# A change to a kernel

A Trainium2 kernel in Tile for eight cores. Each change is traced through the code before it is run; then its result is given, and at the end why.

## The inputs

From the reference program:

~~~python
kernel_name = 'mk_flamingo_gated_d1_seqx_r4_4d35fd'
~~~

The reference program's inputs, by name, type and shape, before any split over the cores:

~~~text
x: bfloat16 [16, 128, 512]
ctx_2048: bfloat16 [16, 128, 512]
g_xattn: bfloat16 [1]
g_ffn: bfloat16 [1]
L0_ffn_w_router: bfloat16 [512, 16]
L0_ffn_w_gate: bfloat16 [16, 512, 256]
L0_ffn_w_up: bfloat16 [16, 512, 256]
L0_ffn_w_down: bfloat16 [16, 256, 512]
L0_ffn_w_sh_gate: bfloat16 [512, 1408]
L0_ffn_w_sh_up: bfloat16 [512, 1408]
L0_ffn_w_sh_down: bfloat16 [1408, 512]
L0_ffn_w_sh_expert_gate: bfloat16 [512, 1]
~~~

## The kernel

This version passes the check below. Parts that the changes do not touch are left out, as marked.

~~~python
import concourse.bass as bass
import concourse.tile as tile
from concourse import mybir
from concourse.libnrt import PhysicalAddress, get_dma_mask_from_physical, logical_to_physical_core_id
from concourse.masks import make_identity
BF = mybir.dt.bfloat16
F32 = mybir.dt.float32
I32 = mybir.dt.int32
ALU = mybir.AluOpType
ACT = mybir.ActivationFunctionType
GROUP = [list(range(8))]
NB, P, M = 2, 128, 512
E, F, SF = 16, 256, 1408
KT = 4
NSF = SF // 128
EPS = 1e-5
HM = 256
C = 96
NT = E * C // 128
ORDER = [4 * q + k for q in range(E // 4) for k in (3, 0, 1, 2)]
SAFE = 72.0
T = NB * P
MAGIC = 0x5F3759DF - (2 << 23)
def input_shard_spec():
    ax = ("core_a", "core_b", "hbm")
    return {"x": (ax, None, None), "ctx_2048": (ax, None, None)}
def kernel(tc, ins, outs):
    nc = tc.nc
    out = outs[0]
    mult, add, sub = ALU.mult, ALU.add, ALU.subtract
    with (
        tc.sbuf_pool(name="wts", bufs=1) as wp,
        tc.sbuf_pool(name="cst", bufs=1) as cp,
        tc.sbuf_pool(name="work", bufs=2) as kp,
        tc.psum_pool(name="ps", bufs=1) as pp,
        tc.manual_schedule(engines={mybir.EngineType.PE}),
    ):
        cnt = [0]
        def flat(ap):
            return ap.rearrange("p o m -> p (o m)")
        def bank(i, shape, dt=F32):
            cnt[0] += 1
            return pp.tile(shape, dt, name=f"bk{cnt[0]}", offset=2048 * i)
        xa = cp.tile([P, NB, M], BF, name="xa")
        x_sb = [xa[:, b] for b in range(NB)]
        c_sb = [cp.tile([P, M], BF, name=f"c{b}") for b in range(NB)]
        gates = cp.tile([P, 2], BF, name="gates")
        wr = cp.tile([P, KT, 17], BF, name="wr")
        for b in range(NB):
            nc.sync.dma_start(out=x_sb[b], in_=ins["x"][b])
            nc.scalar.dma_start(out=c_sb[b][:], in_=ins["ctx_2048"][b])
            nc.sync.dma_start(out=gates[:, b:b + 1], in_=ins[("g_xattn", "g_ffn")[b]].rearrange("(o k) -> o k", o=1).broadcast_to([P, 1]))
        nc.sync.dma_start(out=wr[:, :, 0:16], in_=ins["L0_ffn_w_router"].rearrange("(k p) e -> p k e", p=P))
        nc.sync.dma_start(out=wr[:, :, 16:17], in_=ins["L0_ffn_w_sh_expert_gate"].rearrange("(k p) e -> p k e", p=P),
                          allow_slow_non_contiguous=True)
        wsgu = wp.tile([P, 2, KT, SF], BF, name="wsgu", tag="wsgu")
        wsd = wp.tile([P, NSF, M], BF, name="wsd")
        def load_sh(t):
            nc.sync.dma_start(out=t[:, 0], in_=ins["L0_ffn_w_sh_gate"].rearrange("(k p) f -> p k f", p=P))
            nc.sync.dma_start(out=t[:, 1], in_=ins["L0_ffn_w_sh_up"].rearrange("(k p) f -> p k f", p=P))
        load_sh(wsgu)
        nc.sync.dma_start(out=wsd[:], in_=ins["L0_ffn_w_sh_down"].rearrange("(k p) f -> p k f", p=P))
        wg = wp.tile([P, E, KT, F], BF, name="wg")
        wu = wp.tile([P, E, KT, F], BF, name="wu")
        wd = wp.tile([P, E, 2, M], BF, name="wd")
        for e in ORDER:
            nc.sync.dma_start(out=wg[:, e], in_=ins["L0_ffn_w_gate"][e].rearrange("(k p) f -> p k f", p=P))
            nc.sync.dma_start(out=wu[:, e], in_=ins["L0_ffn_w_up"][e].rearrange("(k p) f -> p k f", p=P))
            nc.sync.dma_start(out=wd[:, e], in_=ins["L0_ffn_w_down"][e].rearrange("(k p) f -> p k f", p=P))
        xna = cp.tile([P, NB, M], BF, name="xna")
        wz = kp.tile([P, 32], F32, name="wz", tag="tt", bufs=1)
        nc.vector.memset(wz[:], 0.0)
        def keep_warm(bk, *ns):
            wps = bank(bk, [32, 16, 32])
            for n in ns:
                nc.tensor.matmul(wps[:, 0:n], lhsT=wz[:], rhs=wz[:].unsqueeze(1).broadcast_to([P, n, 32]), start=True, stop=True)
        keep_warm(7, 16, 16, 6)
        warm = cp.tile([P, 1], F32, name="warm")
        nc.vector.memset(warm[:], 0.0)
        nc.scalar.activation(warm[:], warm[:], ACT.Tanh)
        pidx = cp.tile([P, 1], I32, name="pidx")
        nc.gpsimd.iota(pidx[:], [[0, 1]], base=0, channel_multiplier=1)
        pbit = cp.tile([P, 1], I32, name="pbit")
        nc.vector.tensor_scalar(pbit[:], pidx[:], 16, None, op0=ALU.bitwise_and)
        masks = cp.tile([P, 2], F32, name="masks")
# ... lines 86 to 88 left out
        nhalf = cp.tile([P, 1], F32, name="nhalf")
        nc.gpsimd.memset(nhalf[:], -0.5)
        onea = cp.tile([P, 2, 32], BF, name="onea")
        ones = [onea[:, p] for p in range(2)]
        vta = cp.tile([P, 2, NB, KT, 4, 32], BF, name="vta")
        vt = [[vta[:, p, b] for p in range(2)] for b in range(NB)]
        ident = cp.tile([P, P], BF, name="ident")
        make_identity(nc, ident[:])
        for p in range(2):
            nc.gpsimd.memset(ones[p], 0.0)
# ... lines 99 to 101 left out
        tg = cp.tile([P, 2], F32, name="tg")
        tgh = cp.tile([P, 1], F32, name="tgh")
        pows = []
        def with_eps(st):
            return nc.vector.tensor_scalar(st[:, 2:6:3], st[:, 2:6:3], EPS * M / 2, None, op0=add)
        def rsqrt(var, tag):
            rs = kp.tile([P, 1], F32, name="rs" + tag)
            pows.append(nc.gpsimd.tensor_tensor(rs[:], var, nhalf[:], op=ALU.pow))
            return rs
        qa = cp.tile([P, NB, M], BF, name="qa")
        q = [qa[:, b] for b in range(NB)]
        kma = cp.tile([P, 2, NB, M], BF, name="kma")
        km = [[kma[:, p, b] for p in range(2)] for b in range(NB)]
        kone = [None]
        def behind(inst, other):
            tc.add_manual_dep(inst.ins, other.ins.name,
                              mybir.DependencyInfo(mybir.DependencyClass.NoSync, mybir.DependencyReason.DATA),
                              reason="order of the queue")
        def prep(b):
            st = kp.tile([P, 2, 6], F32, name="sta")
# ... lines 122 to 125 left out
            mv = kp.tile([P, 2], F32, name="mva")
# ... lines 127 to 140 left out
        def vprep(b):
            tp = bank(7, [P, KT, 4, 32], BF)
            for n in range(KT):
                nc.tensor.transpose(tp[:, n].rearrange("p a b -> p (a b)"), c_sb[b][:, n * P:(n + 1) * P], ident[:])
            for p in range(2):
                lead[0] = nc.vector.tensor_copy(vt[b][p][:, :, :, 16 * p:16 * p + 16], tp[:, :, :, 16 * p:16 * p + 16])
                behind(lead[0], kone[0])
        x1a = cp.tile([P, NB, M], F32, name="x1a")
        x1 = [x1a[:, b] for b in range(NB)]
        xn = [xna[:, b] for b in range(NB)]
        xnT = cp.tile([P, KT, T], BF, name="xnT")
        sta = cp.tile([P, NB, 2, 6], F32, name="sta2")
        ok = cp.tile([1, 1], I32, name="ok")
        okf = cp.tile([1, 1], F32, name="okf")
        hblk = cp.tile([P, 8], BF, name="hblk")
        bq = cp.tile([P, NB, 2], F32, name="bq")
        def bounds(b):
            for j, t in enumerate((q[b], c_sb[b][:])):
                behind(nc.vector.tensor_reduce(bq[:, b, j:j + 1], t, axis=mybir.AxisListType.X, op=ALU.max,
                                               apply_absolute_value=True), kone[0])
        def decide(bk):
            pr = kp.tile([P, NB], BF, name="bpr")
            nc.vector.scalar_tensor_tensor(pr[:], bq[:, :, 0], 0.25, bq[:, :, 1], op0=mult, op1=mult)
            ps = bank(bk, [1, NB, 8])
            for b in range(NB):
                nc.tensor.matmul(ps[:, b], lhsT=pr[:, b:b + 1], rhs=hblk[:], start=True, stop=True)
            mx = kp.tile([1, 1], F32, name="bmx")
            nc.vector.tensor_reduce(mx[:], ps[:].rearrange("p a b -> p (a b)"), axis=mybir.AxisListType.X, op=ALU.max)
            nc.vector.tensor_scalar(okf[:], mx[:], SAFE, None, op0=ALU.is_le)
            nc.vector.tensor_copy(ok[:], okf[:])
# ... lines 171 to 173 left out
        def emit_s(pr):
# ... lines 175 to 184 left out
            for gp in range(2):
                pt = kp.tile([P, 2, M], BF, name="pt", tag="pt", bufs=4)[:]
# ... lines 187 to 190 left out
        ab = {}
        def emit_pv(pr, pts):
            b, h, p, npair = pr
            if p == 0 and npair == 0:
# ... lines 195 to 204 left out
        def post_half(b, h):
            cols = slice(h * HM, (h + 1) * HM)
            return post_core([ab[0][:, k] for k in range(2)], x_sb[b][:, cols], x1[b][:, cols], sta[:, b, h], h == 0, b == NB - 1 and h == 1, b == 1 and h == 0, 1 + (b == 1 and h == 1))
        def post_core(acc, xc, x1c, stc, lo, last, split=False, n=1):
            if last:
                o, sm = acc
            else:
                sb = kp.tile([P, 2, HM], F32, name="sb", tag="sb", bufs=1)
# ... lines 213 to 217 left out
            tt = kp.tile([P, HM], F32, name="tt", tag="tt", bufs=1)
            for c in cs:
                nc.vector.transpose(tt[:, c], sm[:, c])
            rc = kp.tile([P, 8, 2], F32, name="rc")
            for k in bs:
                nc.vector.reciprocal(rc[:, k], tt[:].rearrange("p (b s r) -> p b s r", b=8, s=2)[:, k, :, 0])
            r2 = kp.tile([P, 8, 2, 16], F32, name="r2", tag="r2", bufs=1)
            for k in bs:
                nc.vector.tensor_scalar(r2[:, k], rc[:, k].unsqueeze(3).broadcast_to([P, nb, 2, 16]), tg[:, 0:1], None, op0=mult)
            def rest():
                rr = kp.tile([P, HM], F32, name="rr", tag="tt", bufs=1)
                tr = [nc.vector.transpose(rr[:, c], r2[:, k].rearrange("p b s r -> p (b s r)")) for c, k in zip(cs, bs)]
                if n == 2:
                    on = kp.tile([P, 2, HM], F32, name="on", tag="sb", bufs=1)[:, 0]
                else:
                    on = kp.tile([P, HM], F32, name="on", tag="r2", bufs=1)[:]
                for c in cs:
                    nc.vector.tensor_tensor(on[:, c], o[:, c], rr[:, c], op=mult)
                for c in cs:
                    nc.vector.tensor_tensor(x1c[:, c], on[:, c], xc[:, c], op=add)
                nc.vector.bn_stats(stc, x1c)
                if lo and not split:
                    with_eps(stc)
                return tr[0]
            return rest if split else rest()
        done = {}
        def post_norm(b):
            done[b] = norm_core(sta[:, b], x1[b], xn[b], 1 + b)
        def norm_core(st, x1b, xnb, n=1):
            mv = kp.tile([P, 2], F32, name="mvf")
            aggr = nc.vector.bn_aggr(mv[:], st)
            rs = rsqrt(mv[:, 1:2], "f")
            for c in [slice(i * M // n, (i + 1) * M // n) for i in range(n)]:
                last = nc.vector.tensor_scalar(xnb[:, c], x1b[:, c], mv[:, 0:1], rs[:], op0=sub, op1=mult)
            return aggr, last
        def post_tr(b, *bk):
            return tr_core([xn[b][:, k * P:(k + 1) * P] for k in range(KT)], xnT[:, :, b * P:(b + 1) * P], *bk)
        def tr_core(xk, xt, *bks):
            n = KT // len(bks)
            for i, bk in enumerate(bks):
                tp = bank(bk, [P, n, P], BF)
                for k in range(n):
                    nc.tensor.transpose(tp[:, k], xk[n * i + k], ident[:])
                move = nc.vector.tensor_copy if i == len(bks) - 1 else nc.scalar.copy
                last = move(xt[:, n * i:n * i + n], tp[:])
            return last
        comba = cp.tile([P, NB, E], BF, name="comba")
        comb = [comba[:, b] for b in range(NB)]
        msk = [cp.tile([P, E], BF, name=f"msk{b}") for b in range(NB)]
        pma = cp.tile([P, NB, E], BF, name="pma")
        pms = [pma[:, b] for b in range(NB)]
        good = cp.tile([1, 1], I32, name="good")
        G = [cp.tile([P, NT, P], BF, name=f"G{b}") for b in range(NB)]
        Gw = [cp.tile([P, NT, P], BF, name=f"Gw{b}") for b in range(NB)]
        GT = cp.tile([P, NB, NT, P], BF, name="GT")
        def parts(t):
            t4 = t[:].rearrange("p (q k) c -> p q k c", q=4)
            return t4[:, :, :, 0:C], t4[:, :, :, C:P]
        def spread(v):
            v4 = v.rearrange("p (q k) -> p q k", q=4)
            return (v4[:, :, 0:3].unsqueeze(3).broadcast_to([P, 4, 3, C]),
                    v4[:, :, 3:4].unsqueeze(3).broadcast_to([P, 4, 3, 32]))
        def slots(b, e):
            q, k = divmod(e, 4)
            return G[b][:, 3 * q + k, 0:C] if k < 3 else G[b][:, 3 * q:3 * q + 3, C:P]
        gatea = cp.tile([P, NB], F32, name="gatea")
        gate = [gatea[:, b:b + 1] for b in range(NB)]
        def router(b, bk):
            return route_core([xnT[:, k, b * P:(b + 1) * P] for k in range(KT)], msk[b][:], comb[b], gate[b], bk)
        def route_core(xt, mskb, combb, gateb, bk):
            lg = bank(bk, [P, 17])
            for k in range(KT):
                nc.tensor.matmul(lg[:], lhsT=xt[k], rhs=wr[:, k, :], start=k == 0, stop=k == KT - 1)
            ls = kp.tile([P, 17], F32, name="ls")
            nc.vector.tensor_copy(ls[:], lg[:])
            m8 = kp.tile([P, 8], F32, name="m8")
            nc.vector.max(m8[:], ls[:, 0:16])
            nc.vector.tensor_scalar(mskb, ls[:, 0:16], m8[:, 3:4], None, op0=ALU.is_ge)
            def weights(after=None):
                nm = kp.tile([P, 1], F32, name="nm")
                first = [nc.vector.tensor_scalar(nm[:], m8[:, 0:1], -1.0, None, op0=mult)]
                ex = kp.tile([P, 16], F32, name="ex")
                nc.scalar.activation(ex[:], ls[:, 0:16], ACT.Exp, bias=nm[:])
                th = kp.tile([P, 1], F32, name="th")
                nc.scalar.activation(th[:], ls[:, 16:17], ACT.Tanh, scale=0.5)
                em = kp.tile([P, 16], F32, name="em")
                es = kp.tile([P, 1], F32, name="es")
                nc.vector.scalar_tensor_tensor(em[:], ls[:, 0:16], m8[:, 3:4], ex[:], op0=ALU.is_ge, op1=mult, accum_out=es[:])
                er = kp.tile([P, 1], F32, name="er")
                nc.vector.reciprocal(er[:], es[:])
                nc.vector.tensor_scalar(combb, em[:], er[:], tgh[:], op0=mult, op1=mult)
                g1 = kp.tile([P, 1], F32, name="g1")
                first.append(nc.vector.tensor_scalar(g1[:], th[:], 1.0, 0.5, op0=add, op1=mult))
                nc.vector.tensor_scalar(gateb, g1[:], tgh[:], None, op0=mult)
                for inst in first if after else ():
                    behind(inst, after)
            return weights
        def positions(b, bk):
            ps2 = bank(bk, [P, 2 * E])
            ps = ps2[:, 0:E]
            nc.tensor.matmul(ps, lhsT=ustr[:], rhs=msk[b][:], start=True, stop=b == 0)
            if b == 1:
                nc.tensor.matmul(ps, lhsT=uall[:], rhs=msk[0][:], start=False, stop=True)
                for b2 in range(NB):
                    nc.tensor.matmul(ps2[0:1, E:2 * E], lhsT=uall[:, 0:1], rhs=msk[b2][:], start=b2 == 0, stop=b2 == 1)
            pm = pms[b]
            nc.vector.scalar_tensor_tensor(pm, msk[b][:], -128.0, ps, op0=mult, op1=add)
            if b == 1:
                cm = kp.tile([1, 1], F32, name="cm")
                nc.vector.tensor_reduce(cm[:], ps2[0:1, E:2 * E], axis=mybir.AxisListType.X, op=ALU.max)
                nc.vector.tensor_scalar(good[:], cm[:], float(C), okf[:], op0=ALU.is_le, op1=mult)
            at = (iot[:].unsqueeze(1).unsqueeze(1).broadcast_to([P, 4, 3, C]),
                  iot[:].rearrange("p (k c) -> p k c", k=3).unsqueeze(1).broadcast_to([P, 4, 3, 32]))
            def onehot(q, n):
                r = slice(q, q + n)
                return [nc.vector.tensor_tensor(o[:, r], v[:, r], i[:, r], op=ALU.is_equal)
                        for o, v, i in zip(parts(G[b]), spread(pm), at)]
            return onehot
        def weigh(b, q, n):
            r = slice(q, q + n)
            return [nc.gpsimd.tensor_tensor(o[:, r], g[:, r], v[:, r], op=mult)
                    for o, g, v in zip(parts(Gw[b]), parts(G[b]), spread(comb[b]))]
        def gtrans(b, hf, bk):
            n = NT // 2
            tp = bank(bk, [P, n, P], BF)
            for t in range(n):
                nc.tensor.transpose(tp[:, t], Gw[b][:, n * hf + t, :], ident[:])
            nc.any.tensor_copy(GT[:, b, n * hf:n * hf + n, :], tp[:])
        def gather_of(n, b):
            e = ORDER[n]
            if b == 0:
                gps[n] = bank(4 + n % 2, [P, KT, C])
            for k in range(KT):
                o = gps[n][:, k] if e % 4 < 3 else gps[n][:, k].rearrange("p (a c) -> p a c", a=3)
                nc.tensor.matmul(o, lhsT=xn[b][:, k * P:(k + 1) * P], rhs=slots(b, e), start=b == 0 and k == 0,
                                 stop=b == 1, skip_group_check=True)
        gps = {}
        def gather(n):
            for b in range(NB):
                if b or n not in gps:
                    gather_of(n, b)
            xg = kp.tile([P, KT, C], BF, name="xg", bufs=3)
            nc.vector.tensor_copy(xg[:], gps[n][:])
            return xg
        tanhs, mults, plus = [], [], []
        def glu(act, gps, ups, shape, tag, idle=False):
            th = kp.tile(shape, BF, name="th" + tag, tag="th" + tag)
            tanh = nc.scalar.activation(th[:], gps, ACT.Tanh, scale=0.5)
            tanhs.append(tanh)
            sg = kp.tile(shape, BF, name="sg" + tag, tag="sg" + tag)
            if idle == "pool":
                behind(tanh, exps[-1])
                if plus:
                    behind(tanh, plus[-1])
                plus.append(nc.scalar.activation(th[:], th[:], ACT.Copy, bias=1.0))
                fs = [slice(0, 1), slice(1, 2)] if 1 in done else [slice(0, 2)]
                for o, i0, i1 in ((sg, th, gps), (act, sg, ups)):
                    for f in fs:
                        prod = nc.gpsimd.tensor_tensor(o[:, f], i0[:, f], i1[:, f], op=mult)
                        if o is sg and 1 in done:
                            behind(prod, pows[-1])
                return
            if idle == "early":
                behind(tanh, exps[-1])
            stt = nc.vector.scalar_tensor_tensor(sg[:], th[:], 1.0, gps, op0=add, op1=mult)
            if idle == "early":
                behind(stt, copies[-1])
            if idle and idle != "early":
                behind(stt, done[1][0] if idle is True else idle)
                us = kp.tile(shape, BF, name="us" + tag, tag="us" + tag)
                nc.scalar.copy(us[:], ups)
                mults.append(nc.gpsimd.tensor_tensor(act, sg[:], us[:], op=mult))
            else:
                nc.vector.tensor_tensor(act, sg[:], ups, op=mult)
        sacts = {}
        def sh_gu(i0, nf, b, bk, idle=False):
# ... lines 394 to 400 left out
            if idle == "raw":
                rw = kp.tile([P, 2, nf, P], BF, name="rw", tag="rw", bufs=3)
# ... lines 403 to 406 left out
            if idle == "late":
                def finish():
                    rw = kp.tile([P, 2, nf, P], BF, name="rw", tag="rw", bufs=3)
                    behind(nc.scalar.copy(rw[:], gu[:]), exps[-1])
                    sh_act(i0, nf, b, rw, "pool")
                return finish
            sh_act(i0, nf, b, gu, idle)
        def sh_act(i0, nf, b, gu, idle=False):
            a = kp.tile([P, nf, P], BF, name=f"ash{nf}", tag=f"ash{nf}", bufs=(1, 7)[nf - 1])
            glu(a[:], gu[:, 0], gu[:, 1], [P, nf, P], f"s{nf}", idle)
            for f in range(nf):
                sacts[i0 + f, b] = a[:, f]
        def sh_down(i0, nf, b, acc):
            for i in range(i0, i0 + nf):
                nc.tensor.matmul(acc[:], lhsT=sacts[i, b], rhs=wsd[:, i, :], start=i == 0, stop=i == NSF - 1)
        def sh_add(b, acc):
            nc.vector.scalar_tensor_tensor(x1[b], acc[:], gate[b], x1[b], op0=mult, op1=add)
        ustr = cp.tile([P, P], BF, name="ustr")
        uall = cp.tile([P, P], BF, name="uall")
        iot = cp.tile([P, C], BF, name="iot")
# ... lines 427 to 430 left out
        def mid(i):
            if i == 1:
                prep(1)
                for p in range(2):
                    nc.gpsimd.memset(vt[1][p], 0.0)
                nc.gpsimd.memset(ustr[:], 1.0)
                nc.gpsimd.affine_select(out=ustr[:], in_=ustr[:], pattern=[[1, P]], compare_op=ALU.is_gt,
                                        fill=0.0, base=0, channel_multiplier=-1)
                nc.gpsimd.memset(uall[:], 1.0)
                nc.gpsimd.memset(hblk[:], 1.0)
                nc.gpsimd.affine_select(out=hblk[:], in_=hblk[:], pattern=[[-16, 8]], compare_op=ALU.is_ge,
                                        fill=0.0, base=0, channel_multiplier=1)
                nc.gpsimd.affine_select(out=hblk[:], in_=hblk[:], pattern=[[16, 8]], compare_op=ALU.is_ge,
                                        fill=0.0, base=15, channel_multiplier=-1)
                nc.gpsimd.iota(iot[:], [[1, C]], base=-128, channel_multiplier=0, allow_small_or_imprecise_dtypes=True)
                nc.scalar.activation(tg[:], gates[:], ACT.Tanh)
                behind(nc.vector.tensor_scalar(tgh[:], tg[:, 1:2], 0.5, None, op0=mult), kone[0])
            elif i == 2:
                bounds(0)
# ... lines 450 to 457 left out
            elif i == 13:
                behind(half[-1](), copies[0])
            elif i == 14:
                raws[0]("early")
            elif i == 15:
                behind(with_eps(sta[:, 1, 0]), copies[1])
        for i, pr in enumerate(pairs):
            pts = emit_s(pr)
            if i == 0:
                vprep(0)
            else:
                if i == 1:
                    keep_warm(6, 4)
# ... lines 471 to 499 left out
        for hot in hot0[0](1, 1):
            behind(hot, xcopy)
        sh_down(6, 2, 0, sacc[0])
        wts1 = router(1, 6)
        sh_gu(0, 2, 1, 2, True)
        wts1()
        sh_gu(2, 2, 1, 3, True)
        sh_down(8, 3, 0, sacc[0])
        hot0.append(positions(1, 7))
        hot0[1](0, 2)
        for j in range(2):
            for w in weigh(0, j, 1):
                behind(w, mults[1])
        weigh(1, 0, 2)
        sacc[1] = bank(1, [P, M])
        sh_gu(4, 2, 1, 6)
        sh_gu(6, 2, 1, 2)
# ... lines 517 to 523 left out
        sh_down(6, 2, 1, sacc[1])
        xgs[1] = gather(1)
        sh_add(0, sacc[0])
        def ex_gu(n, xg):
            e = ORDER[n]
            gu = bank(2 + n % 2, [P, 2, 2, C])
            for w, W in ((0, wg), (1, wu)):
                for f in range(2):
                    for k in range(KT):
                        nc.tensor.matmul(gu[:, w, f], lhsT=W[:, e, k, f * P:(f + 1) * P], rhs=xg[:, k, :],
                                         start=k == 0, stop=k == KT - 1)
            a = kp.tile([P, 2, C], BF, name="aex", bufs=3)
            glu(a[:], gu[:, 0], gu[:, 1], [P, 2, C], "e")
            return a
        def ex_down(n, a):
            e = ORDER[n]
            q, k = divmod(e, 4)
            if n == E - 1:
                for h in range(2):
                    cols = slice(h * HM, (h + 1) * HM)
                    ps = bank(4 + h, [C, HM])
                    for f in range(2):
                        nc.tensor.matmul(ps[:], lhsT=a[:, f, :], rhs=wd[:, e, f, cols], start=f == 0, stop=f == 1)
                    nc.scalar.copy(ytile(3 * q + k)[0:C, cols], ps[:])
                return
            ps = bank(6 + n % 2, [C, M])
            for f in range(2):
                nc.tensor.matmul(ps[:], lhsT=a[:, f, :], rhs=wd[:, e, f, :], start=f == 0, stop=f == 1)
            if k < 3:
                nc.scalar.copy(ytile(3 * q + k)[0:C], ps[:])
            else:
                nc.scalar.copy(ytile(3 * q)[C:P], ps[0:32])
                def rest():
                    for j in (1, 2):
                        cp3 = nc.scalar.copy(ytile(3 * q + j)[C:P], ps[32 * j:32 * j + 32])
                        if j == 2:
                            behind(cp3, tanhs[-1])
                later.append(rest)
        def ytile(t):
            if t // 2 not in ys:
                ys[t // 2] = kp.tile([P, 2, M], BF, name="y", tag="pt" if t < 8 else "y", bufs=4 if t < 8 else 2)
            return ys[t // 2][:, t % 2]
        def rebuild(live):
            srow = [kp.tile([P, 1], F32, name=f"srow{p}", bufs=1) for p in range(2)]
            lowb = kp.tile([P, 1], I32, name="lowb", bufs=1)
            nc.vector.tensor_scalar(lowb[:], pidx[:], 15, None, op0=ALU.bitwise_and)
            for p in range(2):
                nc.vector.tensor_scalar(srow[p][:], lowb[:], 1.5, mask[1 - p], op0=ALU.is_le, op1=mult)
            qp = Gw[1][:, 4:12].rearrange("p (s k) c -> p s (k c)", s=2)
            pts = [G[j][:].rearrange("p e c -> p (e c)")[:, 0:2 * M].rearrange("p (a m) -> p a m", a=2) for j in range(2)]
            kb = Gw[0][:, 0:8].rearrange("p (s k) c -> p s (k c)", s=2)
            wv = wg[:, 0:NSF].rearrange("p e k f -> p (e k f)").rearrange("p (w k f) -> p w k f", w=2, k=KT)
            load_sh(wv)
            qst = Gw[0][:, 8:12].rearrange("p a c -> p (a c)")
            kst, qm = Gw[1][:, 1], Gw[1][:, 3]
            vst = Gw[1][:, 2:3].rearrange("p a (g c) -> p a g c", g=4)
            ost = kp.tile([P, 32], BF, name="ost", bufs=1)
            nc.gpsimd.memset(GT[:], 0.0)
            nc.gpsimd.memset(pma[:], 0.0)
            for t in range(0, NT, 2):
                ytile(t)
                nc.gpsimd.memset(ys[t // 2][:], 0.0)
            nc.vector.memset(live[:], 0.0)
            with tc.For_i(0, NB) as b:
                ob = bass.ds(b, 1)
                nc.gpsimd.tensor_copy(kb, kma[:, :, ob, :].rearrange("p s o m -> p s (o m)"))
                with tc.For_i(0, KT) as mt:
                    cm = bass.ds(mt * P, P)
                    nc.gpsimd.tensor_copy(qm, flat(qa[:, ob, cm]))
                    for p in range(2):
                        nm = kp.tile([P, 4, 2, 16], BF, name="nmx", bufs=1)
                        nc.vector.memset(nm[:], 0.0)
                        for gp in range(2):
                            ps = bank(2 + 2 * gp, [P, 2, M])
                            for j in range(2):
                                r = slice(64 * gp + 32 * j, 64 * gp + 32 * j + 32)
                                nc.tensor.matmul(ps[:, j], lhsT=qm[r], rhs=kb[r, p], start=True, stop=True)
                            mx = kp.tile([P, 2], F32, name="tmx")
                            nc.vector.tensor_reduce(mx[:], ps[:], axis=mybir.AxisListType.X, op=ALU.max)
                            hi, lo = (nm[:, 2 * gp:2 * gp + 2, 1 - p, c] for c in range(2))
                            nc.vector.tensor_scalar(hi, mx[:], -1.0, None, op0=mult)
                            nc.vector.scalar_tensor_tensor(lo, mx[:], -1.0, hi, op0=mult, op1=sub)
                        tp = bank(6, [P, P], BF)
                        nc.tensor.transpose(tp[:], nm[:].rearrange("p a b c -> p (a b c)"), ident[:])
                        nc.vector.scalar_tensor_tensor(qp[:, p, cm], qm, mask[p], tp[:], op0=mult, op1=add)
                for p in range(2):
                    nc.vector.tensor_scalar(flat(kma[:, p, ob, :]), flat(kma[:, p, ob, :]), srow[p][:], None, op0=add)
                av = [bank(6 + k, [P, M]) for k in range(2)]
                for k in range(2):
                    nc.vector.memset(av[k][:], 0.0)
# ... lines 614 to 641 left out
                with tc.For_i(0, NSF) as i:
# ... lines 643 to 646 left out
                    a = kp.tile([P, 1, P], BF, name="ash1", tag="ash1", bufs=1)
                    glu(a[:, 0], gu[:, 0], gu[:, 1], [P, P], "s1")
                    nc.tensor.matmul(acc[:], lhsT=a[:, 0], rhs=flat(wsd[:, bass.ds(i, 1), :]), start=False, stop=True,
                                     skip_group_check=True)
                nc.vector.scalar_tensor_tensor(x1b, acc[:], gatea[:, ob], x1b, op0=mult, op1=add)
            for e in range(NSF):
                nc.sync.dma_start(out=wg[:, e], in_=ins["L0_ffn_w_gate"][e].rearrange("(k p) f -> p k f", p=P))
        def spill():
            cr = [kp.tile([P, E], F32, name=f"cr{b}", bufs=1) for b in range(NB)]
            for b in range(NB):
                nc.vector.scalar_tensor_tensor(cr[b][:], pms[b], float(C - 128), comb[b], op0=ALU.is_ge, op1=mult)
            with tc.For_i(0, E) as e:
                one = bass.ds(e, 1)
                a = []
                for f in range(2):
                    gu = bank(2 + f, [P, 2, T])
                    for w, W in ((0, wg), (1, wu)):
                        for k in range(KT):
                            nc.tensor.matmul(gu[:, w], lhsT=W[:, one, k, f * P:(f + 1) * P].rearrange("p o f -> p (o f)"),
                                             rhs=xnT[:, k, :], start=k == 0, stop=k == KT - 1)
                    a.append(kp.tile([P, 2, P], BF, name="ash2", tag="ash2", bufs=7)[:].rearrange("p a b -> p (a b)"))
                    glu(a[f], gu[:, 0], gu[:, 1], [P, T], "s2")
                for b in range(NB):
                    ps = bank(4 + b, [P, M])
                    for f in range(2):
                        nc.tensor.matmul(ps[:], lhsT=a[f][:, b * P:(b + 1) * P],
                                         rhs=wd[:, one, f, :].rearrange("p o f -> p (o f)"), start=f == 0, stop=f == 1)
                    nc.vector.scalar_tensor_tensor(x1[b], ps[:], cr[b][:, one], x1[b], op0=mult, op1=add)
        PIECES = [(b, h) for h in range(2) for b in range(NB)]
        NP = len(PIECES)
        accs = {}
        def combine(i, t0, t1):
            b, h = PIECES[i]
            if i not in accs:
                accs[i] = bank(i, [P, HM])
            for t in range(t0, t1):
                nc.tensor.matmul(accs[i][:], lhsT=GT[:, b, t, :], rhs=ytile(t)[:, h * HM:(h + 1) * HM], start=t == 0, stop=t >= t1 - 1,
                                 skip_group_check=True)
        acts, ys, later = {}, {}, []
        acts[0] = ex_gu(0, xgs[0])
        sh_down(8, 3, 1, sacc[1])
        sh_add(1, sacc[1])
        for n, e in enumerate(ORDER):
            if n + 2 < E:
                xgs[n + 2] = gather(n + 2)
            if n + 1 < E:
                acts[n + 1] = ex_gu(n + 1, xgs[n + 1])
                while later:
                    later.pop()()
            if 1 <= n <= 4:
                b, q = (n - 1) % 2, (n + 3) // 2
                for hot in hot0[b](q, 1):
                    behind(hot, tanhs[-1])
                weigh(b, q, 1)
            if n in (1, 2, 5, 6):
                gtrans((n - 1) % 2, n // 4, n % 2)
            ex_down(n, acts[n])
            if n == E - 2:
                with tc.If(goodr == 0, preferred_fallthrough_block=False):
                    okr = nc.values_load(ok[:], min_val=0, max_val=1,
                                         skip_runtime_bounds_check_because="a comparison result is 0 or 1")
                    with tc.If(okr == 0):
                        rebuild(acts[n + 1])
                    spill()
                combine(0, 0, 5)
        combine(0, 5, NT - 1)
        combine(1, 0, 2)
        every = wp.tile([P, NP, 8, HM], BF, name="every", tag="wsgu")
        mine = wp.tile([P, NP, HM], BF, name="mine")
        for i in range(NP):
            b, h = PIECES[i]
            combine(i, (NT - 1, 2, 0, 0)[i], NT)
            nc.vector.tensor_tensor(mine[:, i], accs[i][:], x1[b][:, h * HM:(h + 1) * HM], op=add)
        ov = out.rearrange("(r b) p (h f) -> b h p r f", b=NB, h=2)
        with tc.collective(replica_groups=GROUP, shared_outs=[every[:]], sems=NP) as cc:
            for arm in tc.SwitchCoreId([mybir.EngineType.Pool, mybir.EngineType.SP]):
                me = arm.logical % 8
                base = arm.logical - me
                phys = [logical_to_physical_core_id(base + r, arm.node_id_4) for r in range(8)]
                if me == 0:
                    total = sum(bin(get_dma_mask_from_physical(phys[r], phys[0])).count("1") for r in range(1, 8))
                    cc.wait_entry_barrier(synchronizes=[])
                    for i in range(NP):
                        nc.sync.dma_start(out=ov[PIECES[i]][:, 0, :], in_=mine[:, i])
                        cc.wait_inc(cc.sems[i], total, acquire=[every[:, i]])
                        nc.sync.dma_start(out=ov[PIECES[i]][:, 1:8, :], in_=every[:, i, 1:8])
                else:
                    pa = PhysicalAddress.from_phys(phys[0], node_id=arm.node_id_4)
                    for i in range(NP):
# ... lines 736 to 738 left out
~~~

## The check

Each version is built for the chip and then run in the instruction-level simulator with its race detector on. The run must end, and the outputs must be finite and agree with the reference within bounds. A version can fail by a data race, a semaphore race, a deadlock, NaN or inf, wrong values, a read of memory that it has not written, or a refusal by the build. The simulator fills memory that was never written with NaN and refuses most reads of bytes that still belong to an earlier tile. Tile gives a tile its slot at its first write; tiles of one tag take their slots in the order in which the code first writes them, while other ready work may be reordered; a deadlock over slots is found when the kernel is built.

## Change 1, to the kernel above

~~~diff
--- before.py
+++ after.py
@@ -15,12 +15,10 @@
 NSF = SF // 128
 EPS = 1e-5
 HM = 256
-C = 96
-NT = E * C // 128
-ORDER = [4 * q + k for q in range(E // 4) for k in (3, 0, 1, 2)]
+C = 56
+HS = 64
 SAFE = 72.0
 T = NB * P
-MAGIC = 0x5F3759DF - (2 << 23)
 def input_shard_spec():
     ax = ("core_a", "core_b", "hbm")
     return {"x": (ax, None, None), "ctx_2048": (ax, None, None)}
@@ -63,7 +61,7 @@
         wg = wp.tile([P, E, KT, F], BF, name="wg")
         wu = wp.tile([P, E, KT, F], BF, name="wu")
         wd = wp.tile([P, E, 2, M], BF, name="wd")
-        for e in ORDER:
+        for e in range(E):
             nc.sync.dma_start(out=wg[:, e], in_=ins["L0_ffn_w_gate"][e].rearrange("(k p) f -> p k f", p=P))
             nc.sync.dma_start(out=wu[:, e], in_=ins["L0_ffn_w_up"][e].rearrange("(k p) f -> p k f", p=P))
             nc.sync.dma_start(out=wd[:, e], in_=ins["L0_ffn_w_down"][e].rearrange("(k p) f -> p k f", p=P))
@@ -267,19 +265,12 @@
         pma = cp.tile([P, NB, E], BF, name="pma")
         pms = [pma[:, b] for b in range(NB)]
         good = cp.tile([1, 1], I32, name="good")
-        G = [cp.tile([P, NT, P], BF, name=f"G{b}") for b in range(NB)]
-        Gw = [cp.tile([P, NT, P], BF, name=f"Gw{b}") for b in range(NB)]
-        GT = cp.tile([P, NB, NT, P], BF, name="GT")
-        def parts(t):
-            t4 = t[:].rearrange("p (q k) c -> p q k c", q=4)
-            return t4[:, :, :, 0:C], t4[:, :, :, C:P]
-        def spread(v):
-            v4 = v.rearrange("p (q k) -> p q k", q=4)
-            return (v4[:, :, 0:3].unsqueeze(3).broadcast_to([P, 4, 3, C]),
-                    v4[:, :, 3:4].unsqueeze(3).broadcast_to([P, 4, 3, 32]))
-        def slots(b, e):
-            q, k = divmod(e, 4)
-            return G[b][:, 3 * q + k, 0:C] if k < 3 else G[b][:, 3 * q:3 * q + 3, C:P]
+        G = [cp.tile([P, E // 2, 2, HS], BF, name=f"G{b}") for b in range(NB)]
+        Gw = [cp.tile([P, 12, 2, HS], BF, name=f"Gw{b}") for b in range(NB)]
+        GT = cp.tile([P, NB, E // 2, P], BF, name="GT")
+        aex = [cp.tile([P, 2, 2, HS], BF, name=f"aex{j}") for j in range(3)]
+        def wide(v):
+            return v.rearrange("p (t s) -> p t s", s=2).unsqueeze(3).broadcast_to([P, E // 2, 2, C])
         gatea = cp.tile([P, NB], F32, name="gatea")
         gate = [gatea[:, b:b + 1] for b in range(NB)]
         def router(b, bk):
@@ -313,50 +304,47 @@
                     behind(inst, after)
             return weights
         def positions(b, bk):
-            ps2 = bank(bk, [P, 2 * E])
+            ps2 = bank(bk, [P, 3 * E])
             ps = ps2[:, 0:E]
-            nc.tensor.matmul(ps, lhsT=ustr[:], rhs=msk[b][:], start=True, stop=b == 0)
+            nc.tensor.matmul(ps, lhsT=ustr[:], rhs=msk[b][:], start=True, stop=True)
             if b == 1:
-                nc.tensor.matmul(ps, lhsT=uall[:], rhs=msk[0][:], start=False, stop=True)
                 for b2 in range(NB):
-                    nc.tensor.matmul(ps2[0:1, E:2 * E], lhsT=uall[:, 0:1], rhs=msk[b2][:], start=b2 == 0, stop=b2 == 1)
+                    nc.tensor.matmul(ps2[0:1, (b2 + 1) * E:(b2 + 2) * E], lhsT=uall[:, 0:1], rhs=msk[b2][:], start=True, stop=True)
             pm = pms[b]
             nc.vector.scalar_tensor_tensor(pm, msk[b][:], -128.0, ps, op0=mult, op1=add)
             if b == 1:
                 cm = kp.tile([1, 1], F32, name="cm")
-                nc.vector.tensor_reduce(cm[:], ps2[0:1, E:2 * E], axis=mybir.AxisListType.X, op=ALU.max)
+                nc.vector.tensor_reduce(cm[:], ps2[0:1, E:3 * E], axis=mybir.AxisListType.X, op=ALU.max)
                 nc.vector.tensor_scalar(good[:], cm[:], float(C), okf[:], op0=ALU.is_le, op1=mult)
-            at = (iot[:].unsqueeze(1).unsqueeze(1).broadcast_to([P, 4, 3, C]),
-                  iot[:].rearrange("p (k c) -> p k c", k=3).unsqueeze(1).broadcast_to([P, 4, 3, 32]))
+            at = iot[:].unsqueeze(1).unsqueeze(1).broadcast_to([P, E // 2, 2, C])
             def onehot(q, n):
-                r = slice(q, q + n)
-                return [nc.vector.tensor_tensor(o[:, r], v[:, r], i[:, r], op=ALU.is_equal)
-                        for o, v, i in zip(parts(G[b]), spread(pm), at)]
+                r = slice(2 * q, 2 * q + 2 * n)
+                return [nc.vector.tensor_tensor(G[b][:, r, :, 0:C], wide(pm)[:, r], at[:, r], op=ALU.is_equal)]
             return onehot
         def weigh(b, q, n):
-            r = slice(q, q + n)
-            return [nc.gpsimd.tensor_tensor(o[:, r], g[:, r], v[:, r], op=mult)
-                    for o, g, v in zip(parts(Gw[b]), parts(G[b]), spread(comb[b]))]
+            r = slice(2 * q, 2 * q + 2 * n)
+            if b == 0:
+                return [nc.gpsimd.tensor_tensor(Gw[b][:, r, :, 0:C], G[b][:, r, :, 0:C], wide(comb[b])[:, r], op=mult)]
+            return [nc.gpsimd.tensor_tensor(Gw[b][:, r, 1 - s, 0:C], G[b][:, r, s, 0:C], wide(comb[b])[:, r, s], op=mult)
+                    for s in range(2)]
         def gtrans(b, hf, bk):
-            n = NT // 2
+            n = E // 4
             tp = bank(bk, [P, n, P], BF)
             for t in range(n):
-                nc.tensor.transpose(tp[:, t], Gw[b][:, n * hf + t, :], ident[:])
+                nc.tensor.transpose(tp[:, t], Gw[b][:, n * hf + t].rearrange("p s c -> p (s c)"), ident[:])
             nc.any.tensor_copy(GT[:, b, n * hf:n * hf + n, :], tp[:])
         def gather_of(n, b):
-            e = ORDER[n]
             if b == 0:
-                gps[n] = bank(4 + n % 2, [P, KT, C])
+                gps[n] = bank(4 + n % 2, [P, KT, 2, C])
             for k in range(KT):
-                o = gps[n][:, k] if e % 4 < 3 else gps[n][:, k].rearrange("p (a c) -> p a c", a=3)
-                nc.tensor.matmul(o, lhsT=xn[b][:, k * P:(k + 1) * P], rhs=slots(b, e), start=b == 0 and k == 0,
-                                 stop=b == 1, skip_group_check=True)
+                nc.tensor.matmul(gps[n][:, k, b ^ (n & 1)], lhsT=xn[b][:, k * P:(k + 1) * P], rhs=G[b][:, n // 2, n & 1, 0:C],
+                                 start=True, stop=True)
         gps = {}
         def gather(n):
             for b in range(NB):
                 if b or n not in gps:
                     gather_of(n, b)
-            xg = kp.tile([P, KT, C], BF, name="xg", bufs=3)
+            xg = kp.tile([P, KT, 2, C], BF, name="xg", bufs=3)
             nc.vector.tensor_copy(xg[:], gps[n][:])
             return xg
         tanhs, mults, plus = [], [], []
@@ -437,6 +425,10 @@
                 nc.gpsimd.affine_select(out=ustr[:], in_=ustr[:], pattern=[[1, P]], compare_op=ALU.is_gt,
                                         fill=0.0, base=0, channel_multiplier=-1)
                 nc.gpsimd.memset(uall[:], 1.0)
+                for t in aex:
+                    nc.gpsimd.memset(t[:, :, :, C:HS], 0.0)
+                for t in Gw:
+                    nc.gpsimd.memset(t[:, 0:E // 2, :, C:HS], 0.0)
                 nc.gpsimd.memset(hblk[:], 1.0)
                 nc.gpsimd.affine_select(out=hblk[:], in_=hblk[:], pattern=[[-16, 8]], compare_op=ALU.is_ge,
                                         fill=0.0, base=0, channel_multiplier=1)
@@ -524,65 +516,49 @@
         sh_down(6, 2, 1, sacc[1])
         xgs[1] = gather(1)
         sh_add(0, sacc[0])
-        def ex_gu(n, xg):
-            e = ORDER[n]
-            gu = bank(2 + n % 2, [P, 2, 2, C])
+        def ex_gu(e, xg):
+            gu = bank(2 + e % 2, [P, 2, 2, 2, C])
             for w, W in ((0, wg), (1, wu)):
                 for f in range(2):
                     for k in range(KT):
-                        nc.tensor.matmul(gu[:, w, f], lhsT=W[:, e, k, f * P:(f + 1) * P], rhs=xg[:, k, :],
-                                         start=k == 0, stop=k == KT - 1)
-            a = kp.tile([P, 2, C], BF, name="aex", bufs=3)
-            glu(a[:], gu[:, 0], gu[:, 1], [P, 2, C], "e")
-            return a
-        def ex_down(n, a):
-            e = ORDER[n]
-            q, k = divmod(e, 4)
-            if n == E - 1:
-                for h in range(2):
-                    cols = slice(h * HM, (h + 1) * HM)
-                    ps = bank(4 + h, [C, HM])
-                    for f in range(2):
-                        nc.tensor.matmul(ps[:], lhsT=a[:, f, :], rhs=wd[:, e, f, cols], start=f == 0, stop=f == 1)
-                    nc.scalar.copy(ytile(3 * q + k)[0:C, cols], ps[:])
-                return
-            ps = bank(6 + n % 2, [C, M])
-            for f in range(2):
-                nc.tensor.matmul(ps[:], lhsT=a[:, f, :], rhs=wd[:, e, f, :], start=f == 0, stop=f == 1)
-            if k < 3:
-                nc.scalar.copy(ytile(3 * q + k)[0:C], ps[:])
-            else:
-                nc.scalar.copy(ytile(3 * q)[C:P], ps[0:32])
-                def rest():
-                    for j in (1, 2):
-                        cp3 = nc.scalar.copy(ytile(3 * q + j)[C:P], ps[32 * j:32 * j + 32])
-                        if j == 2:
-                            behind(cp3, tanhs[-1])
-                later.append(rest)
+                        nc.tensor.matmul(gu[:, w, f].rearrange("p s c -> p (s c)"), lhsT=W[:, e, k, f * P:(f + 1) * P],
+                                         rhs=xg[:, k].rearrange("p s c -> p (s c)"), start=k == 0, stop=k == KT - 1)
+            glu(aex[e % 3][:, :, :, 0:C], gu[:, 0], gu[:, 1], [P, 2, 2, C], "e")
+            return aex[e % 3]
+        def ex_down(e, a):
+            nh = 2 if e == E - 1 else 1
+            for h in range(nh):
+                cols = slice(h * M // nh, (h + 1) * M // nh)
+                ps = bank(4 + h if nh == 2 else 6 + e % 2, [P, M // nh])
+                for f in range(2):
+                    nc.tensor.matmul(ps[:], lhsT=a[:, f].rearrange("p s c -> p (s c)"), rhs=wd[:, e, f, cols], start=f == 0, stop=f == 1)
+                nc.scalar.copy(ytile(e)[:, cols], ps[:])
         def ytile(t):
-            if t // 2 not in ys:
-                ys[t // 2] = kp.tile([P, 2, M], BF, name="y", tag="pt" if t < 8 else "y", bufs=4 if t < 8 else 2)
-            return ys[t // 2][:, t % 2]
+            if t // 2 not in ys and t < 14:
+                ys[t // 2] = kp.tile([P, 2, M], BF, name="y", tag="pt" if t < 8 else "y", bufs=4 if t < 8 else 3)
+            if t not in rows:
+                rows[t] = ys[t // 2][:, t % 2] if t < 14 else kp.tile([P, M], BF, name="y1", tag="rw", bufs=3)[:]
+            return rows[t]
         def rebuild(live):
             srow = [kp.tile([P, 1], F32, name=f"srow{p}", bufs=1) for p in range(2)]
             lowb = kp.tile([P, 1], I32, name="lowb", bufs=1)
             nc.vector.tensor_scalar(lowb[:], pidx[:], 15, None, op0=ALU.bitwise_and)
             for p in range(2):
                 nc.vector.tensor_scalar(srow[p][:], lowb[:], 1.5, mask[1 - p], op0=ALU.is_le, op1=mult)
-            qp = Gw[1][:, 4:12].rearrange("p (s k) c -> p s (k c)", s=2)
-            pts = [G[j][:].rearrange("p e c -> p (e c)")[:, 0:2 * M].rearrange("p (a m) -> p a m", a=2) for j in range(2)]
-            kb = Gw[0][:, 0:8].rearrange("p (s k) c -> p s (k c)", s=2)
+            gw = [t[:].rearrange("p t s c -> p t (s c)") for t in Gw]
+            qp = gw[1][:, 4:12].rearrange("p (s k) c -> p s (k c)", s=2)
+            pts = [G[j][:].rearrange("p t s c -> p (t s c)").rearrange("p (a m) -> p a m", a=2) for j in range(2)]
+            kb = gw[0][:, 0:8].rearrange("p (s k) c -> p s (k c)", s=2)
             wv = wg[:, 0:NSF].rearrange("p e k f -> p (e k f)").rearrange("p (w k f) -> p w k f", w=2, k=KT)
             load_sh(wv)
-            qst = Gw[0][:, 8:12].rearrange("p a c -> p (a c)")
-            kst, qm = Gw[1][:, 1], Gw[1][:, 3]
-            vst = Gw[1][:, 2:3].rearrange("p a (g c) -> p a g c", g=4)
+            qst = gw[0][:, 8:12].rearrange("p a c -> p (a c)")
+            kst, qm = gw[1][:, 1], gw[1][:, 3]
+            vst = gw[1][:, 2:3].rearrange("p a (g c) -> p a g c", g=4)
             ost = kp.tile([P, 32], BF, name="ost", bufs=1)
             nc.gpsimd.memset(GT[:], 0.0)
             nc.gpsimd.memset(pma[:], 0.0)
-            for t in range(0, NT, 2):
-                ytile(t)
-                nc.gpsimd.memset(ys[t // 2][:], 0.0)
+            for t in range(E):
+                nc.gpsimd.memset(ytile(t), 0.0)
             nc.vector.memset(live[:], 0.0)
             with tc.For_i(0, NB) as b:
                 ob = bass.ds(b, 1)
@@ -675,24 +651,25 @@
         PIECES = [(b, h) for h in range(2) for b in range(NB)]
         NP = len(PIECES)
         accs = {}
-        def combine(i, t0, t1):
-            b, h = PIECES[i]
-            if i not in accs:
-                accs[i] = bank(i, [P, HM])
+        def combine(h, t0, t1):
+            for b in range(NB):
+                if 2 * h + b not in accs:
+                    accs[2 * h + b] = bank(2 * h + b, [P, HM])
             for t in range(t0, t1):
-                nc.tensor.matmul(accs[i][:], lhsT=GT[:, b, t, :], rhs=ytile(t)[:, h * HM:(h + 1) * HM], start=t == 0, stop=t >= t1 - 1,
-                                 skip_group_check=True)
-        acts, ys, later = {}, {}, []
+                for b in range(NB):
+                    s = b ^ (t & 1)
+                    r = slice(HS * s, HS * s + HS)
+                    nc.tensor.matmul(accs[2 * h + b][:], lhsT=GT[r, b, t // 2, :], rhs=ytile(t)[r, h * HM:(h + 1) * HM],
+                                     start=t == 0, stop=t >= t1 - 1, skip_group_check=True)
+        acts, ys, rows = {}, {}, {}
         acts[0] = ex_gu(0, xgs[0])
         sh_down(8, 3, 1, sacc[1])
         sh_add(1, sacc[1])
-        for n, e in enumerate(ORDER):
+        for n in range(E):
             if n + 2 < E:
                 xgs[n + 2] = gather(n + 2)
             if n + 1 < E:
                 acts[n + 1] = ex_gu(n + 1, xgs[n + 1])
-                while later:
-                    later.pop()()
             if 1 <= n <= 4:
                 b, q = (n - 1) % 2, (n + 3) // 2
                 for hot in hot0[b](q, 1):
@@ -709,13 +686,14 @@
                         rebuild(acts[n + 1])
                     spill()
                 combine(0, 0, 5)
-        combine(0, 5, NT - 1)
+        combine(0, 5, E - 1)
         combine(1, 0, 2)
         every = wp.tile([P, NP, 8, HM], BF, name="every", tag="wsgu")
         mine = wp.tile([P, NP, HM], BF, name="mine")
         for i in range(NP):
             b, h = PIECES[i]
-            combine(i, (NT - 1, 2, 0, 0)[i], NT)
+            if b == 0:
+                combine(h, (E - 1, 2)[h], E)
             nc.vector.tensor_tensor(mine[:, i], accs[i][:], x1[b][:, h * HM:(h + 1) * HM], op=add)
         ov = out.rearrange("(r b) p (h f) -> b h p r f", b=NB, h=2)
         with tc.collective(replica_groups=GROUP, shared_outs=[every[:]], sems=NP) as cc:
~~~

### Trace

**Step 1. The hunks in order.**
- Constants: `C` goes 96 to 56, `HS = 64` is new, and `NT`, `ORDER`, `MAGIC` go.
- Expert weights load in natural order.
- `G`, `Gw`, `GT` take new shapes. `aex` becomes three fixed tiles. `wide` replaces `parts`, `spread` and `slots`.
- `positions`: counts per 128-token block, with `ps2` of 48 columns.
- `onehot`, `weigh`, `gtrans`, `gather_of` and `xg` are reindexed (banks 4/5 and `bk`).
- `mid(1)`: Pool memsets of the pads of `aex` and `Gw`.
- `ex_gu`, `ex_down` (banks 2/3, 6/7, 4/5) and `ytile` (tags `pt`, `y` with 3 slots, `rw` with 3).
- `rebuild`: views and memsets.
- `combine`: half-array matmuls into banks 0 to 3. The main loop and tail follow it.

**Step 2. Constants.** Printed uses of `ORDER`, `NT` and `later` are all replaced. `MAGIC` has no printed use left. Parts of `rebuild` and other functions are left out, so uses there cannot be seen.

**Step 3. Do positions still mean what the readers expect?** `pm = msk * -128 + ps`, with `ps` now the count inside block b, 0 to 127. A chosen token gets -128 + pos; an unchosen one gets 0 or more. `iot` runs from -128 to -73, so only chosen tokens with pos under 56 match. All are integers of magnitude at most 128, exact in bf16. Overflow in `spill` is `pms >= -72` times `comb`; unchosen tokens have `comb` zero. The test `cm <= 56` now reduces columns 16:48, both blocks' counts.

The three matmuls each have `start=True, stop=True`. A later start clears written-bits of the bank in its quadrant but not data, as the Trainium skill's PSUM page states, and nothing accumulates afterwards. The values stand.

**Step 4. Slot algebra, by hand.** `gather_of(n, b)` writes half `b ^ (n & 1)`.
- Expert 0: b=0 in half 0, b=1 in half 1.
- Expert 7: b=0 in half 1, b=1 in half 0.
- Expert 15: the same as 7.

`weigh` for b=0 keeps half `e & 1`; for b=1 it writes `1 - s`, so half 1 for e=0 and 0 for e=7. After `gtrans` these are rows `64 * half + c` of `GT[:, b, e // 2]`. `combine` takes `s = b ^ (t & 1)` on both `GT` and `ytile(t)`: t=0 gives 0 and 1, t=7 gives 1 and 0, t=15 gives 1 and 0. All three agree.

**Step 5. Are one-hot tiles ready in time?** `r = 2q : 2q + 2n`, so one q still covers four experts. Printed: `hot0[0](1, 1)` and `hot0[1](0, 2)`; the call for `hot0[0]` at q=0 falls in left-out lines. In the loop, n=1,3 do b=0 with q=2,3 and n=2,4 do b=1 with q=2,3. `gather(8)` is issued at n=6. `gtrans` at n=1,2 reads pairs 0 to 3, weighed by the q=0,1 calls; at n=5,6 it reads pairs 4 to 7, weighed at n=1 to 4. Every writer is earlier.

**Step 6. Pads.** `gtrans` reads all 128 columns, including 56:64 and 120:128. Those come from `nc.gpsimd.memset(t[:, 0:E // 2, :, C:HS], 0.0)`, covering exactly the eight pairs transposed. The last four pairs of `Gw` only serve `rebuild`. `ex_down` feeds `a[:, f]` at 128 columns; its pads are zeroed in `mid(1)`, and `glu` writes only `0:C`. Output rows 56:64 are thus zero, not NaN. `G` pads are never written, but gathers read only `0:C`; `rebuild` reuses all 1024 elements of `G` as scratch, and the printed `pts` view fits. `rebuild` wrecks `Gw` pads only after n=6.

**Step 7. Does reuse of `aex` race?** `ex_gu(n + 1)` writes `aex[(n+1) % 3]`; the previous reader of that tile is `ex_down(n - 2)`, two trips earlier. `live` at n=14 is `aex[0]`, whose next reader is `ex_down(15)`; `memset(live[:], 0.0)` precedes it. Dependencies through the same tile are tracked.

**Step 8. PSUM sizes and operands.** `gps` and `gu` are 4·112 = 448 fp32, 1792 bytes, inside one bank. `ps` in `ex_down` is 512 or 256 columns. The `act` view has strides 128, 64, 1 and folds to four runs of 56; one-hot operands need at most three free dims. Pool multiplies touch SBUF only. Matmul operands at `GT[r]` and `ytile(t)[r]` both start at 0 or 64, legal row positions.

**Step 9. Is there room?** `G` and `GT` each shrink by 2048 bytes. `y` grows 2048, `aex` and `xg` 384 each, the glu temporaries 256. The total falls.

**Step 10. Slots.** t<8 needs four `pt` tiles of four. t 8 to 13 needs three `y` of three. t=14 and 15 take two of three `rw` slots, the same 1024 bytes as a `[P, 2, 2, P]` tile; the printed raw tiles end with `sh_act`, long before n=14. `ytile(15)` is first met inside the conditional `rebuild`, by `nc.gpsimd.memset(ytile(t), 0.0)`, then written whole by both halves of `ex_down(15)`. So no unwritten byte is read when the branch is skipped. How the builder treats a first write in a branch is not stated; this remains a risk, not a finding.

**Step 11. Do row tiles collide in a bank?** The sequence is: t=0 rows 0 to bank 0, rows 64 to bank 1; t=1 rows 64 to bank 0, rows 0 to bank 1; t=2 rows 0 to bank 0. Bank 0 thus receives both row tiles. The Trainium skill's PSUM page warns that different row tiles may not access one bank at once, and software must keep them apart.

The matmul from t=1 into bank 0 uses the same rows as its predecessor into bank 1, so it streams only after that one. The tensor-engine page states that matmuls start and end in program order; the t=0 write to bank 0 therefore ends no later than that predecessor. The concurrent neighbours are always in different banks. At the seams, t=14 (bank 1, rows 64) meets bank 2, and `combine(1, 0, 2)` ends in bank 3 before t=15 returns to bank 0. The suspicion closes on that order, with thin spacing; a checker stricter than this would object.

**Step 12. Accumulation and tail.** Each of banks 0 to 3 starts at t=0 and runs to t=15: 0:5, 5:15, 15 for h=0, and 0:2, 2:16 for h=1. Both blocks advance in each call, so `b == 0` alone triggering is enough. Bank 1's earlier users (`sacc[1]` and `gtrans` at n=5 among them) are read before n=14; banks 2 and 3 were read by the glus of experts 14 and 15, before `ex_down(15)`.

**Step 13. Forecast.** No certain fault was met. The riskiest new access is the alternation of row tiles within one accumulator bank, closed by `s = b ^ (t & 1)` with both banks interleaved per t. Next is the tile first written inside the branch, closed by the full write in `ex_down`. The version is expected to pass; if it fails, a bank conflict is the first suspect.

Verdict before the run: it passes the check (chance of passing: 69 in 100).

### Result

The version failed with a data race.

~~~text
concourse.bass_interp.WorkerRaceCondition: Worker process crashed during simulation: 1 (exit code 1), 2 (exit code 1), 3 (exit code 1), 4 (exit code 1), 5 (exit code 1), 6 (exit code 1), 7 (exit code 1), 8 (exit code 1)
Worker 1 raised bass_rust.PsumBankConflict: PSUM bank conflict (core 0): PE WRITE(bk132_2199) and the earlier PE WRITE(bk132_2199) both use PSUM bank 0, partitions 0-31, and nothing orders them: the earlier instruction is PE instruction #2090 and engine PE is only synchronized with PE instructions through #2088. PSUM collision: two Tensor Engine matmuls from different row tiles (stationary operands at SBUF partitions 0 and 64, tiling mode 64x128) write the same PSUM bank quadrant (partitions 0-127 and 0-127) without ordering. The PE array runs different row tiles of one tiling mode concurrentl [cut]
Prior Instruction I-2201 :  PE Matmult wait:S[Pool_88]>=53 out=[dt.float32@bk132_2199_set:[[256, 128], [1, 256]]] in=[dt.bfloat16@y_1340_set:[[1024, 64], [1, 256]], dt.bfloat16@GT_229_set:[[2048, 64], [1, 128]]] start_tensor_calc=True stop_tensor_calc=False tile_size=(64, 128) tile_position=(0, 0) ldweights=False  layer=timed_kernel
Current Instruction I-2203 :  PE Matmult wait:S[Pool_88]>=54 out=[dt.float32@bk132_2199_set:[[256, 128], [1, 256]]] in=[dt.bfloat16@y_1340_set+66048:[[1024, 64], [1, 256]], dt.bfloat16@GT_229_set+131072:[[2048, 64], [1, 128]]] start_tensor_calc=False stop_tensor_calc=False tile_size=(64, 128) tile_position=(64, 0) ldweights=False  layer=timed_kernel
Prior Instruction Traceback:
File "kernel.py", line 688, in kernel
combine(0, 0, 5)
File "kernel.py", line 662, in combine
nc.tensor.matmul(accs[2 * h + b][:], lhsT=GT[r, b, t // 2, :], rhs=ytile(t)[r, h * HM:(h + 1) * HM],
~~~

## Trying a fix

Step 11 raised this suspicion and closed it wrongly. The message (cut at "concurrentl") names bank 0: the earlier write I-2201, PE instruction #2090, has its operands at partition 0; the current I-2203 has them at 64, and PE is synchronized only through #2088. In `combine(0, 0, 5)`, `s = b ^ (t & 1)` gives block 0 rows 0:64 at t=0 and rows 64:128 at t=1, both into `accs[0]`; queue order does not order row tiles. Banks 1, 2 and 3 alternate likewise. Each bank needs one row position. `GT[:, b, j]` already holds both experts of pair j for block b, in complementary halves. Storing the halves of `ps` by block, tile `e ^ s`, lets one 128-row matmul consume the pair, keeping capacity 56 and the packed experts.

~~~diff
--- before.py
+++ after.py
@@ -533,5 +533,7 @@
                 for f in range(2):
                     nc.tensor.matmul(ps[:], lhsT=a[:, f].rearrange("p s c -> p (s c)"), rhs=wd[:, e, f, cols], start=f == 0, stop=f == 1)
-                nc.scalar.copy(ytile(e)[:, cols], ps[:])
+                for s in range(2):
+                    r = slice(HS * s, HS * s + HS)
+                    nc.scalar.copy(ytile(e ^ s)[r, cols], ps[r, :])
         def ytile(t):
             if t // 2 not in ys and t < 14:
@@ -658,7 +660,5 @@
             for t in range(t0, t1):
                 for b in range(NB):
-                    s = b ^ (t & 1)
-                    r = slice(HS * s, HS * s + HS)
-                    nc.tensor.matmul(accs[2 * h + b][:], lhsT=GT[r, b, t // 2, :], rhs=ytile(t)[r, h * HM:(h + 1) * HM],
+                    nc.tensor.matmul(accs[2 * h + b][:], lhsT=GT[:, b, t, :], rhs=ytile(2 * t + b)[:, h * HM:(h + 1) * HM],
                                      start=t == 0, stop=t >= t1 - 1, skip_group_check=True)
         acts, ys, rows = {}, {}, {}
@@ -686,7 +686,7 @@
                         rebuild(acts[n + 1])
                     spill()
-                combine(0, 0, 5)
-        combine(0, 5, E - 1)
-        combine(1, 0, 2)
+                combine(0, 0, 3)
+        combine(0, 3, E // 2 - 1)
+        combine(1, 0, 1)
         every = wp.tile([P, NP, 8, HM], BF, name="every", tag="wsgu")
         mine = wp.tile([P, NP, HM], BF, name="mine")
@@ -694,5 +694,5 @@
             b, h = PIECES[i]
             if b == 0:
-                combine(h, (E - 1, 2)[h], E)
+                combine(h, (E // 2 - 1, 1)[h], E // 2)
             nc.vector.tensor_tensor(mine[:, i], accs[i][:], x1[b][:, h * HM:(h + 1) * HM], op=add)
         ov = out.rearrange("(r b) p (h f) -> b h p r f", b=NB, h=2)
~~~

All `combine` matmuls now span 128 rows, so no accumulator sees two row tiles. Pair 0 of block 0 takes expert 0 from half 0 and expert 1 from half 1; block 1 takes the reverse, matching `GT`. Pair 7 is read only after `ex_down(15)`, and `ytile(15)` is now first written before the branch. Space and slot counts stay. Two copies replace one per output bank. The remaining risk is a later fault in values or the tail that the collision hid. Chance of passing: 88 in 100.

The patched version passed the check.

The run confirms the cause and the layout by block; the patched version was not run on a chip. The patch cures the fault: each `combine` matmul now takes all 128 rows. It gives up the half-array matmuls, so neither expert of a pair can be combined before both are stored, and each output bank is copied out by two half-height copies in place of one. "Each bank needs one row position" is too strong: a real wait between the two row tiles would also order them.

## Why change 1 failed

The rule comes from the message and the Trainium skill's PSUM page: different row tiles may not access one bank at the same time, and software must order them. The earlier kernel took `GT[:, b, t, :]`, all 128 rows, so its `combine` had no second row tile. That page measures such collisions as error 1004 or wrong sums. Whether this interleaving overlaps on a chip was not run.

The trace in hindsight. Step 11 went wrong. It found the exact pair and cited the warning, then closed it because matmuls "start and end in program order" and the intervening bank 1 matmul shares rows with the later one. Ends in program order do not show that two write windows are disjoint. The same tensor-engine page starts matmuls of different row tiles about 4 ns apart and lets drains overlap the next fill. The PSUM page asks software for synchronization; spacing by one neighbour is not that. The only wait the message shows on I-2203 is for a Pool count, `S[Pool_88]>=54`.

"The concurrent neighbours are always in different banks" speaks only of adjacent instructions. Step 13 then named `s = b ^ (t & 1)` as the line that closes the risk; it creates it. Step 4's slot algebra was right, but it tested values only, and the patched version still rests on it.

The branch-written tile named as second risk was not reported. In the patched version `ex_down(14)` writes half of `ytile(15)` before the branch, so the pass does not test that risk.

To carry over. When a change splits matmuls into row tiles, list for each PSUM bank the start partition of every stationary operand: two different ones of one tiling mode in the same quadrants need a real wait or an explicit drain between them, and PE queue order or an intervening matmul is not one.
